# Pacing the last expert-weight transposes on TensorE against the scatter of routed rows

A Trainium2 kernel in raw Bass, reviewed for correctness before it was run.

## The reference

~~~python
import numpy as np
import jax
import jax.numpy as jnp
def _softmax(x, axis=-1):
    return jax.nn.softmax(x, axis=axis)
def _gelu(x):
    return jax.nn.gelu(x, approximate=True)
def _silu(x):
    return jax.nn.silu(x)
def _sigmoid(x):
    return jax.nn.sigmoid(x)
def _layernorm(x, axis=-1, eps=1e-05):
    m = jnp.mean(x, axis=axis, keepdims=True)
    v = jnp.var(x, axis=axis, keepdims=True)
    return (x - m) / jnp.sqrt(v + eps)
def _scatter_add(tgt, idx, src, axis=0):
    return tgt.at[idx].add(src)
def _segment_sum(src, seg, n):
    return jax.ops.segment_sum(src, seg, n)
kernel_name = 'mk_flamingo_gated_d2_seqx_r8_b286d2'
def setup_inputs(seed: int=0):
    np.random.seed(seed)
    _w = jnp.asarray
    def _rec_inputs():
        import jax
        import jax.numpy as jnp
        _rk = jax.random.key(seed)
        x = -0.0002928 + 1 * jax.random.normal(jax.random.fold_in(_rk, 1), (4, 256, 128), jnp.float32)
        _lenS = 256 - jax.random.randint(jax.random.fold_in(_rk, 7), (4,), 0, max(1, 256 // 4) + 1, jnp.int32)
        _lenS2 = 512 - jax.random.randint(jax.random.fold_in(_rk, 8), (4,), 0, max(1, 512 // 4) + 1, jnp.int32)
        _ctx_512P = jax.random.normal(jax.random.fold_in(_rk, 11), (4, 16, 64), jnp.float32)
        _ctx_512c = jax.random.dirichlet(jax.random.fold_in(_rk, 511), 0.3 * jnp.ones((16,), jnp.float32), (4, 512))
        _ctx_512t = jnp.einsum('bsk,bkd->bsd', _ctx_512c, _ctx_512P)
        _ctx_512t = _ctx_512t * jax.lax.rsqrt(jnp.mean(jnp.square(_ctx_512t)) + 1e-12) * 0.953939
        ctx_512 = 0.00222621 + 0.99962 * (_ctx_512t + 0.3 * jax.random.normal(jax.random.fold_in(_rk, 611), (4, 512, 64), jnp.float32))
        _g = jax.random.normal(jax.random.fold_in(_rk, 9001), (2, 2), jnp.float32)
        _g = jnp.sign(_g) * jnp.maximum(jnp.abs(_g), 1.0) + (_g == 0) * 1.0
        g_xattn = _g[0]
        g_ffn = _g[1]
        return (x, ctx_512, g_xattn, g_ffn)
    x, ctx_512, g_xattn, g_ffn = _rec_inputs()
    def _L0_xattn_setup():
        import jax, jax.numpy as jnp
        import numpy as np
        B, T, TC, C, CC, H = (2, 256, 64, 128, 64, 16)
        D = C // H
        def _heads(t):
            b, l, _ = t.shape
            return t.reshape(b, l, H, D).transpose(0, 2, 1, 3)
        key = jax.random.key(seed)
        ks = jax.random.split(key, 18)
        w = lambda k, i, o: jax.random.normal(k, (i, o), jnp.float32) / np.sqrt(i).astype(np.float32)
        return {'x': jax.random.normal(ks[0], (B, T, C), jnp.float32), 'cross_input': jax.random.normal(ks[1], (B, TC, CC), jnp.float32), 'Wk': w(ks[2], C, C), 'bk': jnp.zeros((C,), jnp.float32), 'Wq': w(ks[3], C, C), 'bq': jnp.zeros((C,), jnp.float32), 'Wv': w(ks[4], C, C), 'bv': jnp.zeros((C,), jnp.float32), 'Wck': w(ks[5], CC, C), 'bck': jnp.zeros((C,), jnp.float32), 'Wcq': w(ks[6], C, C), 'bcq': jnp.zeros((C,), jnp.float32), 'Wcv': w(ks[7], CC, C), 'bcv': jnp.zeros((C,), jnp.float32), 'Wp': w(ks[8], C, C), 'bp': jnp.zeros((C,), jnp.float32)}
    _L0_xattn_all = _L0_xattn_setup()
    _L0_xattn_in = {k: v for k, v in _L0_xattn_all.items() if k in ('Wk', 'bk', 'Wq', 'bq', 'Wv', 'bv', 'Wck', 'bck', 'Wcq', 'bcq', 'Wcv', 'bcv', 'Wp', 'bp')}
    del _L0_xattn_all
    def _L0_ffn_setup():
        import jax, jax.numpy as jnp
        import numpy as np
        TOP_K = 2
        CAPACITY_FACTOR = 1.25
        def _moe_forward(x, gate_w, wi_gate, wi_up, wo):
            B, S, D = x.shape
            E = wi_gate.shape[0]
            N = B * S
            capacity = max(int(N / E * CAPACITY_FACTOR), 1)
            x_flat = x.reshape(N, D)
            router_logits = x_flat @ gate_w.T
            router_probs = jax.nn.softmax(router_logits, axis=-1)
            top_k_probs, top_k_idx = jax.lax.top_k(router_probs, TOP_K)
            top_k_probs = top_k_probs / jnp.sum(top_k_probs, axis=-1, keepdims=True)
            out = jnp.zeros_like(x_flat)
            experts = jnp.arange(E, dtype=jnp.int32)
            for k in range(TOP_K):
                eid = top_k_idx[:, k]
                ew = top_k_probs[:, k]
                onehot = (eid[:, None] == experts[None, :]).astype(jnp.int32)
                pos_all = jnp.cumsum(onehot, axis=0) - 1
                pos = jnp.take_along_axis(pos_all, eid[:, None].astype(jnp.int32), axis=1)[:, 0]
                valid = pos < capacity
                pos_c = jnp.where(valid, pos, 0)
                disp = jnp.zeros((E, capacity, D), x_flat.dtype).at[eid, pos_c].add(jnp.where(valid[:, None], x_flat, 0.0))
                gate = jax.nn.silu(jnp.einsum('ecd,efd->ecf', disp, wi_gate))
                up = jnp.einsum('ecd,efd->ecf', disp, wi_up)
                expert_out = jnp.einsum('ecf,edf->ecd', gate * up, wo)
                tok_out = expert_out[eid, pos_c]
                out = out + jnp.where(valid[:, None], ew[:, None] * tok_out, 0.0)
            return out.reshape(B, S, D)
        key = jax.random.key(seed)
        k1, k2, k3, k4, k5 = jax.random.split(key, 5)
        B, S, D, F, E = (4, 256, 128, 512, 8)
        return {'x': jax.random.normal(k1, (B, S, D), dtype=jnp.float32), 'gate_w': jax.random.normal(k2, (E, D), dtype=jnp.float32) * 0.02, 'wi_gate': jax.random.normal(k3, (E, F, D), dtype=jnp.float32) * 0.02, 'wi_up': jax.random.normal(k4, (E, F, D), dtype=jnp.float32) * 0.02, 'wo': jax.random.normal(k5, (E, D, F), dtype=jnp.float32) * 0.02}
    _L0_ffn_all = _L0_ffn_setup()
    _L0_ffn_in = {k: v for k, v in _L0_ffn_all.items() if k in ('gate_w', 'wi_gate', 'wi_up', 'wo')}
    del _L0_ffn_all
    def _L1_xattn_setup():
        import jax, jax.numpy as jnp
        import numpy as np
        B, LQ, LK = (8, 256, 256)
        QD, KD, VD = (128, 64, 64)
        key = jax.random.key(seed)
        ks = jax.random.split(key, 9)
        s = 0.02
        return {'query': jax.random.normal(ks[0], (B, LQ, QD), jnp.float32), 'key': jax.random.normal(ks[1], (B, LK, KD), jnp.float32), 'value': jax.random.normal(ks[2], (B, LK, VD), jnp.float32), 'Wq': jax.random.normal(ks[3], (QD, QD), jnp.float32) * s, 'bq': jnp.zeros((QD,), jnp.float32), 'Wk': jax.random.normal(ks[4], (KD, QD), jnp.float32) * s, 'bk': jnp.zeros((QD,), jnp.float32), 'Wv': jax.random.normal(ks[5], (VD, QD), jnp.float32) * s, 'bv': jnp.zeros((QD,), jnp.float32)}
    _L1_xattn_all = _L1_xattn_setup()
    _L1_xattn_in = {k: v for k, v in _L1_xattn_all.items() if k in ('Wq', 'bq', 'Wk', 'bk', 'Wv', 'bv')}
    del _L1_xattn_all
    def _L1_ffn_setup():
        import jax, jax.numpy as jnp
        import numpy as np
        E = 8
        K = 2
        DIM = 128
        DFF = 256
        def _moe(x, Wg, bg, w1, w2):
            B, S, D = x.shape
            t = x.reshape(-1, D)
            logits = t @ Wg.T + bg
            probs = jax.nn.softmax(logits, axis=-1)
            topw, topi = jax.lax.top_k(probs, K)
            topw = topw / jnp.sum(topw, axis=-1, keepdims=True)
            combine = jnp.sum(jax.nn.one_hot(topi, E, dtype=t.dtype) * topw[..., None], axis=1)
            def body(acc, packed):
                w1e, w2e, ce = packed
                h = t @ w1e.T
                gate, up = jnp.split(h, 2, axis=-1)
                a = jax.nn.silu(gate) * up
                o = a @ w2e.T
                return (acc + ce[:, None] * o, None)
            out, _ = jax.lax.scan(body, jnp.zeros_like(t), (w1, w2, combine.T))
            return out.reshape(B, S, D)
        key = jax.random.key(seed)
        ks = jax.random.split(key, 5)
        B, S = (4, 256)
        x = jax.random.normal(ks[0], (B, S, DIM), dtype=jnp.float32)
        Wg = jax.random.normal(ks[1], (E, DIM), dtype=jnp.float32) * 0.02
        bg = jax.random.normal(ks[2], (E,), dtype=jnp.float32) * 0.02
        w1 = jax.random.normal(ks[3], (E, DFF, DIM), dtype=jnp.float32) * 0.02
        w2 = jax.random.normal(ks[4], (E, DIM, DFF // 2), dtype=jnp.float32) * 0.02
        return {'x': x, 'Wg': Wg, 'bg': bg, 'w1': w1, 'w2': w2}
    _L1_ffn_all = _L1_ffn_setup()
    _L1_ffn_in = {k: v for k, v in _L1_ffn_all.items() if k in ('Wg', 'bg', 'w1', 'w2')}
    del _L1_ffn_all
    return {'x': x, 'ctx_512': ctx_512, 'g_xattn': g_xattn, 'g_ffn': g_ffn, 'L0_xattn_Wk': _L0_xattn_in['Wk'], 'L0_xattn_bk': _L0_xattn_in['bk'], 'L0_xattn_Wq': _L0_xattn_in['Wq'], 'L0_xattn_bq': _L0_xattn_in['bq'], 'L0_xattn_Wv': _L0_xattn_in['Wv'], 'L0_xattn_bv': _L0_xattn_in['bv'], 'L0_xattn_Wck': _L0_xattn_in['Wck'], 'L0_xattn_bck': _L0_xattn_in['bck'], 'L0_xattn_Wcq': _L0_xattn_in['Wcq'], 'L0_xattn_bcq': _L0_xattn_in['bcq'], 'L0_xattn_Wcv': _L0_xattn_in['Wcv'], 'L0_xattn_bcv': _L0_xattn_in['bcv'], 'L0_xattn_Wp': _L0_xattn_in['Wp'], 'L0_xattn_bp': _L0_xattn_in['bp'], 'L0_ffn_gate_w': _L0_ffn_in['gate_w'], 'L0_ffn_wi_gate': _L0_ffn_in['wi_gate'], 'L0_ffn_wi_up': _L0_ffn_in['wi_up'], 'L0_ffn_wo': _L0_ffn_in['wo'], 'L1_xattn_Wq': _L1_xattn_in['Wq'], 'L1_xattn_bq': _L1_xattn_in['bq'], 'L1_xattn_Wk': _L1_xattn_in['Wk'], 'L1_xattn_bk': _L1_xattn_in['bk'], 'L1_xattn_Wv': _L1_xattn_in['Wv'], 'L1_xattn_bv': _L1_xattn_in['bv'], 'L1_ffn_Wg': _L1_ffn_in['Wg'], 'L1_ffn_bg': _L1_ffn_in['bg'], 'L1_ffn_w1': _L1_ffn_in['w1'], 'L1_ffn_w2': _L1_ffn_in['w2']}
def reference(x, ctx_512, g_xattn, g_ffn, L0_xattn_Wk, L0_xattn_bk, L0_xattn_Wq, L0_xattn_bq, L0_xattn_Wv, L0_xattn_bv, L0_xattn_Wck, L0_xattn_bck, L0_xattn_Wcq, L0_xattn_bcq, L0_xattn_Wcv, L0_xattn_bcv, L0_xattn_Wp, L0_xattn_bp, L0_ffn_gate_w, L0_ffn_wi_gate, L0_ffn_wi_up, L0_ffn_wo, L1_xattn_Wq, L1_xattn_bq, L1_xattn_Wk, L1_xattn_bk, L1_xattn_Wv, L1_xattn_bv, L1_ffn_Wg, L1_ffn_bg, L1_ffn_w1, L1_ffn_w2):
    import jax
    import jax.numpy as jnp
    def _L0_xattn_ref(x, cross_input, Wk, bk, Wq, bq, Wv, bv, Wck, bck, Wcq, bcq, Wcv, bcv, Wp, bp):
        import jax, jax.numpy as jnp
        import numpy as np
        B, T, TC, C, CC, H = (2, 256, 64, 128, 64, 16)
        D = C // H
        def _heads(t):
            b, l, _ = t.shape
            return t.reshape(b, l, H, D).transpose(0, 2, 1, 3)
        scale = np.float32(1.0 / np.sqrt(D))
        q = _heads(x @ Wq + bq)
        k = _heads(x @ Wk + bk)
        v = _heads(x @ Wv + bv)
        att = jnp.einsum('bhqd,bhkd->bhqk', q, k) * scale
        causal = jnp.tril(jnp.ones((T, T), bool))
        att = jnp.where(causal[None, None], att, -jnp.inf)
        y = jnp.einsum('bhqk,bhkd->bhqd', jax.nn.softmax(att, axis=-1), v)
        qc = _heads(x @ Wcq + bcq)
        kc = _heads(cross_input @ Wck + bck)
        vc = _heads(cross_input @ Wcv + bcv)
        attc = jnp.einsum('bhqd,bhkd->bhqk', qc, kc) * scale
        y = y + jnp.einsum('bhqk,bhkd->bhqd', jax.nn.softmax(attc, axis=-1), vc)
        y = y.transpose(0, 2, 1, 3).reshape(x.shape[0], T, C)
        return y @ Wp + bp
    def _L0_ffn_ref(x, gate_w, wi_gate, wi_up, wo):
        import jax, jax.numpy as jnp
        import numpy as np
        TOP_K = 2
        CAPACITY_FACTOR = 1.25
        def _moe_forward(x, gate_w, wi_gate, wi_up, wo):
            B, S, D = x.shape
            E = wi_gate.shape[0]
            N = B * S
            capacity = max(int(N / E * CAPACITY_FACTOR), 1)
            x_flat = x.reshape(N, D)
            router_logits = x_flat @ gate_w.T
            router_probs = jax.nn.softmax(router_logits, axis=-1)
            top_k_probs, top_k_idx = jax.lax.top_k(router_probs, TOP_K)
            top_k_probs = top_k_probs / jnp.sum(top_k_probs, axis=-1, keepdims=True)
            out = jnp.zeros_like(x_flat)
            experts = jnp.arange(E, dtype=jnp.int32)
            for k in range(TOP_K):
                eid = top_k_idx[:, k]
                ew = top_k_probs[:, k]
                onehot = (eid[:, None] == experts[None, :]).astype(jnp.int32)
                pos_all = jnp.cumsum(onehot, axis=0) - 1
                pos = jnp.take_along_axis(pos_all, eid[:, None].astype(jnp.int32), axis=1)[:, 0]
                valid = pos < capacity
                pos_c = jnp.where(valid, pos, 0)
                disp = jnp.zeros((E, capacity, D), x_flat.dtype).at[eid, pos_c].add(jnp.where(valid[:, None], x_flat, 0.0))
                gate = jax.nn.silu(jnp.einsum('ecd,efd->ecf', disp, wi_gate))
                up = jnp.einsum('ecd,efd->ecf', disp, wi_up)
                expert_out = jnp.einsum('ecf,edf->ecd', gate * up, wo)
                tok_out = expert_out[eid, pos_c]
                out = out + jnp.where(valid[:, None], ew[:, None] * tok_out, 0.0)
            return out.reshape(B, S, D)
        return _moe_forward(x, gate_w, wi_gate, wi_up, wo)
    def _L1_xattn_ref(query, key, value, Wq, bq, Wk, bk, Wv, bv):
        import jax, jax.numpy as jnp
        import numpy as np
        B, LQ, LK = (8, 256, 256)
        QD, KD, VD = (128, 64, 64)
        q = jnp.einsum('bld,de->ble', query, Wq) + bq
        k = jnp.einsum('bld,de->ble', key, Wk) + bk
        v = jnp.einsum('bld,de->ble', value, Wv) + bv
        scores = jnp.einsum('bqe,bke->bqk', q, k)
        attn = jax.nn.softmax(scores, axis=-1)
        out = jnp.einsum('bqk,bke->bqe', attn, v)
        return out
    def _L1_ffn_ref(x, Wg, bg, w1, w2):
        import jax, jax.numpy as jnp
        import numpy as np
        E = 8
        K = 2
        DIM = 128
        DFF = 256
        def _moe(x, Wg, bg, w1, w2):
            B, S, D = x.shape
            t = x.reshape(-1, D)
            logits = t @ Wg.T + bg
            probs = jax.nn.softmax(logits, axis=-1)
            topw, topi = jax.lax.top_k(probs, K)
            topw = topw / jnp.sum(topw, axis=-1, keepdims=True)
            combine = jnp.sum(jax.nn.one_hot(topi, E, dtype=t.dtype) * topw[..., None], axis=1)
            def body(acc, packed):
                w1e, w2e, ce = packed
                h = t @ w1e.T
                gate, up = jnp.split(h, 2, axis=-1)
                a = jax.nn.silu(gate) * up
                o = a @ w2e.T
                return (acc + ce[:, None] * o, None)
            out, _ = jax.lax.scan(body, jnp.zeros_like(t), (w1, w2, combine.T))
            return out.reshape(B, S, D)
        return _moe(x, Wg, bg, w1, w2)
    x = x + jnp.tanh(g_xattn[0]) * _L0_xattn_ref(_layernorm(x, axis=-1), ctx_512, L0_xattn_Wk, L0_xattn_bk, L0_xattn_Wq, L0_xattn_bq, L0_xattn_Wv, L0_xattn_bv, L0_xattn_Wck, L0_xattn_bck, L0_xattn_Wcq, L0_xattn_bcq, L0_xattn_Wcv, L0_xattn_bcv, L0_xattn_Wp, L0_xattn_bp)
    x = x + jnp.tanh(g_ffn[0]) * _L0_ffn_ref(_layernorm(x, axis=-1), L0_ffn_gate_w, L0_ffn_wi_gate, L0_ffn_wi_up, L0_ffn_wo)
    x = x + jnp.tanh(g_xattn[1]) * _L1_xattn_ref(_layernorm(x, axis=-1), ctx_512, ctx_512, L1_xattn_Wq, L1_xattn_bq, L1_xattn_Wk, L1_xattn_bk, L1_xattn_Wv, L1_xattn_bv)
    x = x + jnp.tanh(g_ffn[1]) * _L1_ffn_ref(_layernorm(x, axis=-1), L1_ffn_Wg, L1_ffn_bg, L1_ffn_w1, L1_ffn_w2)
    return x
_drawn_inputs = setup_inputs
def setup_inputs(seed=0):
    import zlib
    import numpy as np
    out = dict(_drawn_inputs(seed))
    spreads = {'g_ffn': (-1.0, 0.6),
     'L0_xattn_bk': (0.0, 0.8),
     'L0_xattn_bq': (0.0, 0.561),
     'L0_xattn_bv': (0.0, 0.1),
     'L0_xattn_bck': (0.0, 0.8),
     'L0_xattn_bcq': (0.0, 0.506),
     'L0_xattn_bcv': (0.0, 0.1),
     'L0_xattn_bp': (0.0, 0.1),
     'L1_xattn_bq': (0.0, 0.8),
     'L1_xattn_bk': (0.0, 0.8),
     'L1_xattn_bv': (0.0, 0.1)}
    factors = {'L0_ffn_gate_w': 8.0,
     'L0_ffn_wi_gate': 8.0,
     'L0_ffn_wi_up': 8.0,
     'L0_ffn_wo': 8.0,
     'L1_xattn_Wq': 4.823,
     'L1_xattn_Wk': 4.96,
     'L1_ffn_Wg': 8.0,
     'L1_ffn_bg': 8.0,
     'L1_ffn_w1': 8.0,
     'L1_ffn_w2': 8.0}
    for name, (base, spread) in spreads.items():
        noise = np.random.default_rng([zlib.crc32(name.encode()), seed]).standard_normal(out[name].shape)
        drawn = base * np.exp(spread * noise) if base else spread * noise
        out[name] = jnp.asarray(drawn.astype(out[name].dtype))
    for name, factor in factors.items():
        out[name] = (out[name] * factor).astype(out[name].dtype)
    return out
~~~

## The kernel before

This version passed the check below.

Parts that the change does not touch are left out, as marked.

~~~python
from contextlib import ExitStack
import concourse.bass as bass
from concourse import mybir
F32 = mybir.dt.float32
BF16 = mybir.dt.bfloat16
U32 = mybir.dt.uint32
ALU = mybir.AluOpType
ACT = mybir.ActivationFunctionType
AX = mybir.AxisListType
P = 128
BANK = 512
EPS = 1e-5
CAPACITY_FACTOR = 1.25
NEG = -1.0e30
Q_PART = (0, 0, 0, 1, 1, 2)
K_PART = (0, 1, 2, 0, 1, 0)
B_Q, B_CQ, B_K = range(3)
def flamingo_gated_kernel(nc, a, out):
    B, S, D = a["x"].shape
    SC, DC = a["ctx_512"].shape[1:]
    H = 16
    HD = D // H
    SCALE = float(HD) ** -0.5
    NT = B * S // P
    QT = S // P
    NC = B * SC // P
    CT = SC // P
    TOK = B * S
    E = a["L0_ffn_gate_w"].shape[0]
    NF0 = a["L0_ffn_wi_gate"].shape[1] // P
    NF1 = a["L1_ffn_w1"].shape[1] // 2 // P
    CAPACITY = max(int(TOK / E * CAPACITY_FACTOR), 1)
    assert D == P and QT == 2 and CT == 4 and NF1 == 1 and NF0 == 4 and E == 8 and HD == 8
    PAIR, PAR = H // 2, 2
    NPROD = len(Q_PART)
    GROUP = 64 // HD
    M_ROW = NPROD
    QW = 2 * S
    KW = S + SC
    XW = QW + KW
    HA = HD + 1
    QUAD = 4
    ZW = 4 * (D + 1)
    NPT = 2 * 3 * QUAD
    P_BATCHES = 3
    S2_BANK, S2_RING = 4, 3
    ctx = ExitStack()
    with ctx:
        def sb(name, shape, dt=F32):
            return ctx.enter_context(nc.sbuf_tensor(name, shape, dt))
        def sem(name):
            return ctx.enter_context(nc.semaphore(name))
# ... lines 53 to 101 left out
        N_P_PARTS = P_BATCHES * 3 * XW // (2 * BANK)
        N_P_MORE = NPT - 2 * (2 * XW // BANK) - N_P_PARTS
# ... lines 104 to 135 left out
        EW = 3 * NF0 * P
        N_SPARE = 2
        assert KW * PAIR // 2 == 2 * EW
        SLOTS = 2 * CAPACITY
        NST = 3
        ST_ROWS = (P, P, SLOTS - 2 * P)
        assert 0 < ST_ROWS[2] <= P and SLOTS % 64 == 0
        HALF = D // 2
        assert ST_ROWS[2] == HALF
        ZROWS = E * SLOTS
        rows_in = nc.dram_tensor("rows_in", [ZROWS, D + 1], F32, kind="Internal").ap()
        rows_back = nc.dram_tensor("rows_back", [2 * TOK, D], F32, kind="Internal").ap()
# ... lines 148 to 169 left out
        AFTER_HH = 2 * NF0 * SLOTS
# ... lines 171 to 185 left out
        psum = ctx.enter_context(nc.psum_tensor("psum", [P, 8 * BANK], F32))
# ... lines 187 to 193 left out
        wide_in = sem("wide_in")
        in_late = sem("in_late")
        consts = sem("consts")
        zero_in = sem("zero_in")
        pad_in = [sem(f"pad_in{n}") for n in range(B)]
        perm_in = sem("perm_in")
        tanh_in = sem("tanh_in")
        stats_in = [sem(f"stats_in{i}") for i in range(4)]
        rstd_in = [sem(f"rstd_in{i}") for i in range(4)]
        h_in = [sem(f"h_in{i}") for i in range(4)]
        job_done = sem("job_done")
        job_act = sem("job_act")
        high_act = sem("high_act")
        rest_in = sem("rest_in")
        mid_in = sem("mid_in")
        parts_in = sem("parts_in")
        early_in = sem("early_in")
        self_in = sem("self_in")
        cat_in = [sem(f"cat_in{n}") for n in range(B)]
        s1_full = sem("s1_full")
        s1_free = sem("s1_free")
        split_in = sem("split_in")
        mrow_in = [sem(f"mrow_in{n}") for n in range(2 * B)]
        s2_full = sem("s2_full")
        p_in = sem("p_in")
        masked = sem("masked")
        pv_done = sem("pv_done")
        ot_in = sem("ot_in")
        o_full = sem("o_full")
        o_clear = sem("o_clear")
        y_tail = sem("y_tail")
        rec_in = sem("rec_in")
        y_in = sem("y_in")
        xb_in = sem("xb_in")
        yt_full = sem("yt_full")
        yt_in = sem("yt_in")
        gw_in = sem("gw_in")
        proj_full = sem("proj_full")
        x1_in = sem("x1_in")
        x3_in = sem("x3_in")
        x4_in = sem("x4_in")
        ht_full = [sem(f"ht_full{i}") for i in range(4)]
        ht_act = [sem(f"ht_act{i}") for i in range(4)]
        ht_dve = [sem(f"ht_dve{i}") for i in range(4)]
        lg_full = [sem(f"lg_full{i}") for i in range(2)]
        gap_in = [sem(f"gap_in{i}") for i in range(2)]
        e_gap_in = [sem(f"e_gap_in{i}") for i in range(2)]
        pick_in = sem("pick_in")
        zeroed = sem("zeroed")
        put_in = sem("put_in")
        back_in = sem("back_in")
        put_out = sem("put_out")
        xs_in = [sem(f"xs_in{e}") for e in range(E)]
        xt_full = sem("xt_full")
        xt_in = sem("xt_in")
        eo_out = [sem(f"eo_out{i}") for i in range(2)]
        got_in = [sem(f"got_in{s}") for s in range(2)]
        count_full = sem("count_full")
        raw_in = [sem(f"raw_in{e}") for e in range(E)]
        raw1_in = sem("raw1_in")
        tr_full = [sem(f"tr_full{i}") for i in range(2)]
        wt_in = [sem(f"wt_in{i}") for i in range(2)]
        gu_full = [sem(f"gu_full{i}") for i in range(2)]
        sg_in = [sem(f"sg_in{i}") for i in range(2)]
        hh_in = [sem(f"hh_in{i}") for i in range(2)]
        dn_full = [sem(f"dn_full{i}") for i in range(2)]
        dn_taken = [sem(f"dn_taken{i}") for i in range(2)]
        kv1_full = sem("kv1_full")
        kv1_act = sem("kv1_act")
        q1_full = sem("q1_full")
        q1_act = sem("q1_act")
        sc1_full = sem("sc1_full")
        nm1_in = sem("nm1_in")
        p1_in = sem("p1_in")
        p1t_full = sem("p1t_full")
        p1t_in = sem("p1t_in")
        o1_full = sem("o1_full")
        stored = sem("stored")
        dve_step = sem("dve_step")
        act_step = sem("act_step")
        pool_step = sem("pool_step")
        def linker(eng, s):
            count = [0]
            def link(ins):
                count[0] += 1
                ins.then_inc(s, 1)
                eng.wait_ge(s, count[0])
            return link
        assert NC // 4 == B
        jobs = [(kind, 0) for kind in ("ct", "ck", "xt", "bias", "q", "k")]
        for b in range(1, B):
            jobs += [(kind, b) for kind in ("xt", "ct", "q", "k", "ck")]
        N_FIRST = len(jobs) - 5
        for b in range(B):
            jobs += [("v", b), ("cv", b)]
        jobs.append(("bv", 0))
        JOB_RING = (4, 5, 6)
        job_bank = [j % 8 if j < N_FIRST else JOB_RING[(j - N_FIRST) % len(JOB_RING)] for j in range(len(jobs))]
        N_TO_MIX = len(jobs) - N_FIRST
        def job_at(kind, index):
            return jobs.index((kind, index))
        def taken_count(j):
            return j + 1
        def wait_taken(eng, j):
            eng.wait_ge(job_act, taken_count(j))
        NPART = 2 * B
        PP = PAIR // 2
        def units_of(part):
            first = PP * (part % 2)
            cross = [("cross", part, t, pair) for t in range(QT) for pair in range(first, first + PP)]
            late = [("late", part, 1, g) for g in range(first // 2, (first + PP) // 2)]
            early = [("early", part, 0, first // 4)]
            if part == 0:
                return cross + late + early
            return late[:1] + cross[:PP] + early + cross[PP:] + late[1:]
        TURN_LAG = 2
        N1 = len(units_of(0))
        pass1 = []
        for n in range(NPART):
            u = units_of(n)
            if n:
                u.insert(TURN_LAG, ("turn", n - 1))
            pass1 += u
        turn_at = {u[1]: i for i, u in enumerate(pass1) if u[0] == "turn"}
        turn_at[NPART - 1] = len(pass1)
        split_after = {b: max(i for i, u in enumerate(pass1) if u[0] != "turn" and u[1] == b)
                       for b in range(NPART)}
        LEAD = N1 + 7
        def pass1_before(step):
            return min(len(pass1), LEAD + -(-step * (N1 + 1) // (3 * PP)))
        NHEAD = B * H
        def q_cols(kind):
            return kind * S
        def k_cols(kind):
            return kind * S
        NHT = TOK // BANK
        TPH = BANK // P
        EARLY = 3 * QT
        EARLY_AT = dict(rows=81, project=83, turn=89, router=91, count=94)
        def groups_of(i):
            return {0: ((0, 2), (2, 4), (4, 8)), 1: ((0, EARLY), (EARLY, 8))}.get(i, ((0, 4), (4, 8)))
        def expert_weights(e):
            return [a["L0_ffn_wi_gate"][e].rearrange("(n f) d -> f n d", f=P),
                    a["L0_ffn_wi_up"][e].rearrange("(n f) d -> f n d", f=P),
                    a["L0_ffn_wo"][e].rearrange("d (n f) -> d n f", f=P)]
        block = ctx.enter_context(nc.Block())
        O_BANK = 7
        TAKE_AT = 9
        N_ZERO = 2
        FAR = 1.0e6
        N_CONSTS = 13
        DOWN_AFTER = 1
        KV1_BANK = [2, 3, 4, 5] * 2
        N_IN_LATE = 10
        N_IN_WCK, N_IN_WQ, N_IN_W = 2, 6, 7
        UNITS1 = [(s, e) for s in range(NHT) for e in range(E)]
        CHOOSE_AFTER, WEIGH_AFTER = 2, 3
        HALF_AFTER = 1
        DN_BANK = [6, 7, 1, 0]
        W_BANK = [4, 5]
        WEIGH_AT = 12
        def taken_after(i):
            return 0 if i < WEIGH_AFTER else min(i, 2 * (i - WEIGH_AFTER) + 1)
        LG_BANK = [(1, 3), (0,)]
        COUNT_BANK = [0, 7]
        GW_AT = 2 * P
        RSTD_AFTER, RSTD_PUT = 3 * H + 2 * QUAD - 1, 8
        def every(cat, b, r):
            return cat[r:P:GROUP, b]
        def lay_out_q(b):
            for r in range(NPROD):
                yield every(qcat, b, r), parts[:, b, Q_PART[r], 0:QW]
        def lay_out_k(b, first, end):
            for r in range(NPROD):
                yield every(kcat, b, r)[:, :, first:end], parts[:, b, K_PART[r], QW + first:QW + end]
        SPLIT_DVE = 2
        SPLIT_POOL = 1
        def wait_laid(eng, b):
            eng.wait_ge(cat_in[b], 16 * 2 * NPROD)
            if b == 0:
                eng.wait_ge(self_in, 16 * NPROD)
        NG = NHEAD // QUAD
        STEPS = 3 * QUAD // 2
        TURN_AT, TURN_TAIL = 4, 1
        ROUNDS_AT = ((0,), (1, 2), (3,), (4,), (5,), ())
        TAIL = NG - 5
        assert pass1_before(STEPS * (TAIL + 2)) == len(pass1)
        TURN_BANK = 3
        LAST_TURN = STEPS * (TAIL + 2) + 1
        O_BANKS = (O_BANK, 2)
        def o_bank(n):
            return O_BANKS[max(n - TAIL, 0) % 2]
        s2_place, ot_place = {}, {}
        for step in range(STEPS * (NG + 1)):
            if step < STEPS * NG:
                for par in range(PAR):
                    s2_place[2 * step + par] = len(s2_place) + len(ot_place)
            if step % STEPS == TURN_AT and 2 * STEPS <= step < (TAIL + 2) * STEPS:
                ot_place[step // STEPS - 2] = len(s2_place) + len(ot_place)
        def s2_bank(place):
            return bank(S2_BANK + place % S2_RING)
        def unit_of(head, part):
            return 6 * (head // 2) + 2 * part + head % 2
        @block.sync
        def _(sp):
            x_in, c_in = a["x"].rearrange("b (t p) d -> p (b t) d", p=P), a["ctx_512"].rearrange("b (t p) d -> p (b t) d", p=P)
            sp.dma_start(x_sb[:, 0:QT, :], x_in[:, 0:QT, :]).then_inc(in_x[0], 16)
            sp.dma_start(c_sb[:, 0:CT, :], c_in[:, 0:CT, :]).then_inc(in_ctx[0], 16)
            for w, name in ((w_q, "Wq"), (w_cq, "Wcq"), (w_k, "Wk")):
                sp.dma_start(w[:, :], a["L0_xattn_" + name]).then_inc(in_wq, 16)
            sp.dma_start(x_sb[:, QT:NT, :], x_in[:, QT:NT, :]).then_inc(in_x[1], 16)
            sp.dma_start(c_sb[:, CT:NC, :], c_in[:, CT:NC, :]).then_inc(in_ctx[1], 16)
            def pad(b):
                for r in (M_ROW, M_ROW + 1):
                    sp.dma_start(every(kcat, b, r), ones_b[:, :]).then_inc(pad_in[b], 16)
                    sp.dma_start(every(qcat, b, r), zeros[:, 0:QW // 2].bitcast(BF16)).then_inc(pad_in[b], 16)
            def lay_out_batch(b):
                sp.wait_ge(parts_in, b + 1)
                for q, k in zip(lay_out_q(b), lay_out_k(b, 0, KW)):
                    for dst, src in (q, k):
                        sp.dma_start(dst, src).then_inc(cat_in[b], 16)
            sp.wait_ge(zero_in, 2)
            pad(0)
            sp.wait_ge(early_in, 1)
            for dst, src in lay_out_k(0, S, KW):
                sp.dma_start(dst, src).then_inc(cat_in[0], 16)
            sp.wait_ge(early_in, 2)
            for dst, src in lay_out_q(0):
                sp.dma_start(dst, src).then_inc(cat_in[0], 16)
            sp.wait_ge(parts_in, 1)
            for dst, src in lay_out_k(0, 0, S):
                sp.dma_start(dst, src).then_inc(self_in, 16)
            count = [0]
            def load(dst, src):
                sp.dma_start(dst, src).then_inc(in_late, 16)
                count[0] += 1
            def load_late():
                load(b_p[:, :], a["L0_xattn_bp"].partition_broadcast(P))
                load(gw_rows[:, 0, :], a["L0_ffn_gate_w"])
                load(gw_rows[:, 1, :], a["L1_ffn_Wg"])
                load(b_g[:, :], a["L1_ffn_bg"].partition_broadcast(P))
                load(w1_q[:, :], a["L1_xattn_Wq"])
                load(b1_row[:, :], a["L1_xattn_bq"].unsqueeze(0))
                for w, n in ((w1_k, "k"), (w1_v, "v")):
                    load(w[0:DC, :], a["L1_xattn_W" + n])
                    load(w[DC:DC + 1, :], a["L1_xattn_b" + n].unsqueeze(0))
                assert count[0] == N_IN_LATE, count[0]
            def load_experts(b):
                if b < 3:
                    sp.wait_ge(s2_full, 3 * H * (b + 1))
                for e in (2 * b, 2 * b + 1):
                    for m, w in enumerate(expert_weights(e)):
                        sp.dma_start(raw[e][:, m, :, :], w).then_inc(raw_in[e], 16)
            lay_out_batch(1)
            pad(1)
            pad(2)
            zero_rows = [(rows_in, ZW), (rows_back, 4 * D)]
            for n in range(NPART):
                sp.wait_ge(s1_free, turn_at[n] + 1)
                for par in range(PAR):
                    r = 3 * PP * 2 * par
                    first = 64 * par + M_ROW
                    dst = qcat[first:first + 2 * GROUP + 1:GROUP, n // 2]
                    if n % 2 == 0 and par == 0:
                        sp.wait_ge(pad_in[n // 2], 16 * 4)
                    sp.dma_start(dst[:, PP * (n % 2):PP * (n % 2 + 1), :],
                                 nmax_t[r:r + 3 * PP * 2, n % 2, :]).then_inc(mrow_in[n], 16)
                if n == 0:
                    lay_out_batch(2)
                if n == 1:
                    load_late()
                    pad(3)
                    lay_out_batch(3)
                if n in (2, 3):
                    for rows, w in zero_rows[n - 2:n - 1]:
                        n_each = rows.shape[0] * rows.shape[1] // P // w
                        sp.dma_start(rows.rearrange("r d -> (r d)").rearrange("(p m w) -> p m w", p=P, w=w),
                                     zeros[:, 0:w].unsqueeze(1).to_broadcast([P, n_each, w])).then_inc(zeroed, 16)
                if n >= 4 and n % 2 == 0:
                    load_experts(n // 2 - 2)
            load_experts(2)
            sp.wait_ge(pv_done, NG)
            load_experts(3)
            sp.wait_ge(put_out, 16 * 2 * NT)
            for e in range(E):
                first = e * SLOTS
                sp.dma_start(xs[:, e, 0:2, :], rows_in[first:first + 2 * P, :].rearrange("(p t) d -> p t d", t=2))\
                    .then_inc(xs_in[e], 16)
                sp.dma_start(xs[0:ST_ROWS[2], e, 2, :], rows_in[first + 2 * P:first + SLOTS, :]).then_inc(xs_in[e], 16)
            w1 = a["L1_ffn_w1"].rearrange("e (m p) d -> m p e d", m=2)
            raw1_of = [w1[0], w1[1], a["L1_ffn_w2"].rearrange("e d f -> d e f")]
            sp.wait_ge(tr_full[0], 3 * E)
            for m in range(3):
                sp.dma_start(raw1[:, :, m, :], raw1_of[m]).then_inc(raw1_in, 16)
            for i in range(2):
                sp.wait_ge(eo_out[i], 16 * 3 * (E // 2))
            back = rows_back.rearrange("(k t p) d -> k p t d", k=2, p=P)
            for s in range(NHT):
                half = slice(s * TPH, (s + 1) * TPH)
                for k in range(2):
                    sp.dma_start(got[:, k, half, :], back[k, :, half, :]).then_inc(got_in[s], 16)
            out_v = out.rearrange("b (t p) d -> p (b t) d", p=P)
            for s in range(NHT):
                sp.wait_ge(x4_in, s + 1)
                sp.dma_start(out_v[:, s * TPH:(s + 1) * TPH, :], x_sb[:, s * TPH:(s + 1) * TPH, :]).then_inc(stored, 16)
            sp.wait_ge(stored, 16 * NHT)
        @block.gpsimd
        def _(pool):
            link = linker(pool, pool_step)
            made = [0]
            def const(ins):
                made[0] += 1
                ins.then_inc(consts, 1)
                pool.wait_ge(consts, made[0])
            link(pool.memset(ident[:, :], 0.0))
            const(pool.affine_select(out=ident[:, :], in_=ident[:, :], pattern=[[-1, P]], compare_op=ALU.not_equal,
                                     fill=1.0, base=0, channel_multiplier=1))
            const(pool.memset(half_neg[:, :], -0.5))
            const(pool.memset(c_t[DC:DC + 1, 0:SC], 1.0))
            pool.memset(ones_b[:, :], 1.0).then_inc(zero_in, 1)
            def rstd_group(i, first, end):
# ... lines 515 to 600 left out
            def put(t, k):
                pool.indirect_dma_start(out=rows_in[0:E * SLOTS, :],
                                        out_offset=bass.IndirectOffsetOnAxis(ap=put_at[:, k, t:t + 1], axis=0),
                                        in_=h_rows[:, t, :], in_offset=None, bounds_check=E * SLOTS - 1,
                                        oob_is_err=False).then_inc(put_out, 16)
            pool.wait_ge(zeroed, 16 * N_ZERO)
            pool.wait_ge(put_in, 1)
# ... lines 608 to 799 left out
        def _(dve):
# ... lines 801 to 900 left out
            def divide_last(n):
                dve.wait_ge(o_full, n + 1)
                dve.wait_ge(y_in, min(n - 1, TAIL))
                turned = bank(TURN_BANK).rearrange("p (k h c) -> p k h c", k=2 * QT, h=QUAD)
                link(dve.reciprocal(o_rec[:, n % 2], turned[:, :, :, HD]))
                link(dve.tensor_tensor(o_n[:, n % 2], turned[:, :, :, 0:HD],
                                       o_rec[:, n % 2].unsqueeze(3).to_broadcast([P, 2 * QT, QUAD, HD]), ALU.mult))
                b, at = n // (H // QUAD), n % (H // QUAD) * QUAD * HD
# ... lines 909 to 1127 left out
        def _(pe):
# ... lines 1129 to 1290 left out
            ROUNDS = 2 + CT
# ... lines 1292 to 1333 left out
                    skip = max(d - first, 0)
                    ins = pe.matmul(dst[:, :, skip:n, :], ones_b[:, 0:P], pick_b[:, :, first + skip - d:end - d, :],
                                    start=False, stop=(d == end - 1), skip_group_check=True)
                ins.then_inc(count_full, 1)
            def route_early(step):
                if step == EARLY_AT["rows"]:
                    pe.wait_ge(s1_free, len(pass1) + 1)
                    turn_rows(y_sb, y_ready, yt_full, 0, 0, 4)
                    pe.wait_ge(in_late, 16 * N_IN_LATE)
                    for layer in range(2):
                        pe.transpose(bank(1)[:, GW_AT + layer * E:GW_AT + (layer + 1) * E], gw_rows[:, layer, :],
                                     ident[0:E, 0:E])
                    pe.transpose(bank(1)[:, GW_AT + 2 * E:GW_AT + 2 * E + 1], b1_row[:, :], ident[0:1, 0:1])
                    turn_rows(y_sb, y_ready, yt_full, 1, 4, EARLY)
                elif step == EARLY_AT["project"]:
                    project_rows(1, 0, 0, 0, 4)
                    pe.wait_ge(gw_in, 1)
                    project_rows(2, 1, 2 * P, 4, EARLY)
                elif step == EARLY_AT["turn"]:
                    turn_rows(h_sb, h_ready, ht_full[1], 0, 0, 4)
                    turn_rows(h_sb, h_ready, ht_full[1], 1, 4, EARLY)
                elif step == EARLY_AT["router"]:
                    route_rows(2, LG_BANK[0][0], 0, EARLY)
                elif step == EARLY_AT["count"]:
                    count_rows(0, 0, EARLY)
            for step in range(STEPS * NG):
                n, k = step // STEPS, step % STEPS
                while done < pass1_before(step):
                    pass1_unit(done)
                    done += 1
                scores2(step)
                if n >= 1:
                    for r in ROUNDS_AT[k]:
                        values(n - 1, r)
                if step == LAST_TURN:
                    pe.wait_ge(s1_free, len(pass1))
                    turn_maxima(NPART - 1, 0)
                if n >= 2 and k == (TURN_AT if n < TAIL + 2 else TURN_TAIL):
                    turn_values(n - 2)
                route_early(step)
            for r in range(ROUNDS):
                values(NG - 1, r, range(0, 2))
            turn_values(NG - 2)
            for r in range(ROUNDS):
                values(NG - 1, r, range(2, QUAD))
            turn_values(NG - 1)
            pe.wait_ge(p_in, len(s2_place) + len(ot_place))
            def transpose_weights(e, j):
                k = 3 * e + j
                if j == 0:
                    pe.wait_ge(raw_in[e], 48)
                if k >= 2:
                    pe.wait_ge(wt_in[0], k - 1)
                for f in range(NF0):
                    ins = pe.transpose(bank(W_BANK[k % 2])[:, f * P:(f + 1) * P], raw[e][:, j, f, :], ident[:, :])
                ins.then_inc(tr_full[0], 1)
            turned = [0]
            def turn_weights(n):
                for i in range(n):
                    transpose_weights(turned[0] // 3, turned[0] % 3)
                    turned[0] += 1
            turn_rows(y_sb, y_ready, yt_full, 0, EARLY, NT)
            turn_weights(1)
            project_rows(3, 1, 0, EARLY, NT)
            turn_weights(5)
            def transpose_half(i, s):
                for t in range(TPH):
                    pe.wait_ge(h_in[i], s * TPH + t + 1)
                    ins = pe.transpose(bank(s)[:, t * P:(t + 1) * P], h_sb[:, s * TPH + t, :], ident[:, :])
                ins.then_inc(ht_full[i], 1)
            def transpose_h(i):
                for s in range(NHT):
                    transpose_half(i, s)
            def router():
                for t in range(NT):
                    pe.wait_ge((ht_act if t < TPH else ht_dve)[3], 1)
                    ins = pe.matmul(bank(LG_BANK[1][0])[:, t * E:(t + 1) * E], h_t[:, t * P:(t + 1) * P], gw_t[:, 1, :],
                                    start=True, stop=True)
                ins.then_inc(lg_full[1], 1)
            def routed_experts():
                def transpose_rows(e):
                    pe.wait_ge(xs_in[e], 16 * 2)
                    if e > 0:
                        pe.wait_ge(xt_in, e)
                    for t in range(NST):
                        m = ST_ROWS[t]
                        ins = pe.transpose(bank(7)[:, t * P:t * P + m], xs[0:m, e, t, 0:D], ident[0:m, 0:m])
                    ins.then_inc(xt_full, 1)
                def go_down(e):
                    pe.wait_ge(wt_in[0], 3 * (e + 1))
                    pe.wait_ge(hh_in[0], NF0 * (e + 1))
                    if e > 0:
                        pe.wait_ge(dn_taken[0], e)
                    for t in range(NST - 1):
                        for f in range(NF0):
                            pe.matmul(bank(6)[:, t * D:(t + 1) * D], hh[:, e % 2, f, t * P:(t + 1) * P],
                                      w_t[e][:, 2, f * P:(f + 1) * P], start=(f == 0), stop=(f == NF0 - 1))
                    for f in range(NF0):
                        for side in range(2):
                            first = f * P + side * HALF
                            ins = pe.matmul(bank(6)[side * HALF:(side + 1) * HALF, 2 * D:2 * D + HALF],
                                            hh[:, e % 2, f, 2 * P:SLOTS], w_t[e][:, 2, first:first + HALF],
                                            start=(f == 0), stop=(f == NF0 - 1), skip_group_check=True)
                    ins.then_inc(dn_full[0], 1)
                transpose_rows(0)
                for e in range(E):
                    for f in range(NF0):
                        i = NF0 * e + f
                        if f == 0:
                            pe.wait_ge(wt_in[0], 3 * e + 2)
                            pe.wait_ge(xt_in, e + 1)
                        if i == 1:
                            pe.wait_ge(wt_in[0], 3 * E)
                        if i >= 2:
                            pe.wait_ge(hh_in[0], i - 1)
                        for m in range(2):
                            ins = pe.matmul(bank(2 + 2 * (i % 2) + m)[:, 0:SLOTS], w_t[e][:, m, f * P:(f + 1) * P],
                                            xs_t[:, e % 2, :], start=True, stop=True)
                        ins.then_inc(gu_full[0], 1)
                        if f == DOWN_AFTER and e > 0:
                            go_down(e - 1)
                        if f == 2 and e + 1 < E:
                            transpose_rows(e + 1)
                go_down(E - 1)
            def dense_experts():
                transpose_half(3, 0)
                def go_down(n):
                    s, e = UNITS1[n]
                    pe.wait_ge(hh_in[1], n + 1)
                    if n >= 4:
                        pe.wait_ge(dn_taken[1], n - 3)
                    for t in range(TPH):
                        ins = pe.matmul(bank(DN_BANK[n % 4])[:, t * P:(t + 1) * P], hh1[:, n % 2, t * P:(t + 1) * P],
                                        w1_t[:, e, 2, :], start=True, stop=True)
                    ins.then_inc(dn_full[1], 1)
                for i, (s, e) in enumerate(UNITS1):
                    if e == 0:
                        pe.wait_ge([ht_act, ht_dve][s][3], 1)
                    if i == 1:
                        pe.wait_ge(x3_in, NT)
                    if i >= 2:
                        pe.wait_ge(hh_in[1], i - 1)
                    for m in range(2):
                        ins = pe.matmul(bank(2 + 2 * (i % 2) + m), w1_t[:, e, m, :],
                                        h_t[:, s * BANK:(s + 1) * BANK], start=True, stop=True)
                    ins.then_inc(gu_full[1], 1)
                    if i == HALF_AFTER:
                        transpose_half(3, 1)
                        router()
                    elif i == HALF_AFTER + 1:
                        for n in range(i):
                            go_down(n)
                    elif i > HALF_AFTER + 1:
                        go_down(i - 1)
                go_down(len(UNITS1) - 1)
            turn_rows(h_sb, h_ready, ht_full[1], 0, EARLY, NT)
            turn_weights(1)
            route_rows(3, LG_BANK[0][1], EARLY, NT)
            turn_weights(3)
            count_rows(1, EARLY, NT)
            turn_weights(3 * E - turned[0])
            routed_experts()
            def context(j):
                if j >= 4:
                    pe.wait_ge(kv1_act, j - 3)
                dst = bank(KV1_BANK[j])
                if j < B:
                    ins = pe.matmul(dst, w1_k[:, :], c_t[:, j * SC:(j + 1) * SC], start=True, stop=True)
                else:
                    for c in range(CT):
                        tok = (CT * (j - B) + c) * P
                        ins = pe.matmul(dst[:, c * P:(c + 1) * P], c_t[:, tok:tok + P], w1_v[:, :],
                                        start=True, stop=True)
                ins.then_inc(kv1_full, 1)
            for j in range(2 * B):
                context(j)
            pe.wait_ge(raw1_in, 16 * 3)
            pe.wait_ge(wt_in[0], 3 * E)
            for e in range(E):
                if e >= 2:
                    pe.wait_ge(wt_in[1], e - 1)
                for m in range(3):
                    ins = pe.transpose(bank(e % 2)[:, m * P:(m + 1) * P], raw1[:, e, m, :], ident[:, :])
                ins.then_inc(tr_full[1], 1)
            pe.wait_ge(wt_in[1], E)
            transpose_h(2)
            pe.wait_ge(kv1_act, 2 * B)
            for s in range(NHT):
                pe.wait_ge([ht_act, ht_dve][s][2], 1)
                pe.matmul(bank(4 + s), w1_q[:, :], h_t[:, s * BANK:(s + 1) * BANK],
                          start=True, stop=True).then_inc(q1_full, 1)
            def scores1(t):
                pe.wait_ge(q1_act, t // TPH + 1)
                if t >= 2:
                    pe.wait_ge(p1_in, t - 1)
                b = t // QT
                pe.matmul(bank(t % 2), q1_t[:, t // TPH, t % TPH * P:(t % TPH + 1) * P], k1_t[:, b * SC:(b + 1) * SC],
                          start=True, stop=True).then_inc(sc1_full, 1)
            def values1(t):
                pe.wait_ge(p1t_in, t + 1)
                if t < NHT:
                    pe.wait_ge(q1_act, t + 1)
                if t >= 2:
                    pe.wait_ge(x3_in, t - 1)
                for c in range(CT):
                    ins = pe.matmul(bank(4 + t % 2)[:, 0:D], p1_t[:, t % 2, c * P:(c + 1) * P], v1[:, CT * (t // QT) + c, :],
                                    start=(c == 0), stop=(c == CT - 1))
                ins.then_inc(o1_full, 1)
            scores1(0)
            for t in range(NT):
                if t + 1 < NT:
                    scores1(t + 1)
                pe.wait_ge(p1_in, t + 1)
                if t >= 2:
                    pe.wait_ge(p1t_in, t - 1)
                for c in range(CT):
                    ins = pe.transpose(bank(2 + t % 2)[:, c * P:(c + 1) * P], p1[:, t % 2, c * P:(c + 1) * P], ident[:, :])
                ins.then_inc(p1t_full, 1)
                if t >= 1:
                    values1(t - 1)
            values1(NT - 1)
            dense_experts()
_INS = ['x', 'ctx_512', 'g_xattn', 'g_ffn', 'L0_xattn_Wk', 'L0_xattn_bk', 'L0_xattn_Wq', 'L0_xattn_bq', 'L0_xattn_Wv',
        'L0_xattn_bv', 'L0_xattn_Wck', 'L0_xattn_bck', 'L0_xattn_Wcq', 'L0_xattn_bcq', 'L0_xattn_Wcv', 'L0_xattn_bcv',
        'L0_xattn_Wp', 'L0_xattn_bp', 'L0_ffn_gate_w', 'L0_ffn_wi_gate', 'L0_ffn_wi_up', 'L0_ffn_wo', 'L1_xattn_Wq',
        'L1_xattn_bq', 'L1_xattn_Wk', 'L1_xattn_bk', 'L1_xattn_Wv', 'L1_xattn_bv', 'L1_ffn_Wg', 'L1_ffn_bg',
        'L1_ffn_w1', 'L1_ffn_w2']
def kernel(**inputs):
    import numpy as _np
    import concourse.bacc as _bacc
    from concourse import mybir as _mybir
    from concourse.bass_utils import run_bass_kernel_spmd as _run
    nc = _bacc.Bacc("TRN2", target_bir_lowering=False, num_devices=1)
    arrays, aps = {}, {}
    for name in _INS:
        arr = _np.ascontiguousarray(inputs[name])
        arrays[f"in_{name}_dram"] = arr
        aps[name] = nc.dram_tensor(f"in_{name}_dram", arr.shape, _mybir.dt.from_np(arr.dtype),
                                   kind="ExternalInput").ap()
    out = nc.dram_tensor("out_0_dram", inputs["x"].shape, _mybir.dt.float32, kind="ExternalOutput").ap()
    flamingo_gated_kernel(nc, aps, out)
    r = _run(nc, [arrays], core_ids=[0])
    return r.results[0]["out_0_dram"]
~~~

## The change

TensorE finishes transposing the layer-0 expert weights before the scattered token rows have reached `rows_in` and come back through `xs`, so it idles just before the routed experts. The change holds back the last five of the 24 weight transposes. One is released when all but one of the row scatters are counted in `put_out`, and the other `HELD = 4` when all of them are. TensorE then has work close to the start of `routed_experts()`, and the transposes and their results are unchanged.

~~~diff
--- before.py
+++ after.py
@@ -350,8 +350,9 @@
         CHOOSE_AFTER, WEIGH_AFTER = 2, 3
         HALF_AFTER = 1
         DN_BANK = [6, 7, 1, 0]
         W_BANK = [4, 5]
+        HELD = 4
         WEIGH_AT = 12
         def taken_after(i):
             return 0 if i < WEIGH_AFTER else min(i, 2 * (i - WEIGH_AFTER) + 1)
         LG_BANK = [(1, 3), (0,)]
@@ -1490,9 +1491,13 @@
             turn_weights(1)
             route_rows(3, LG_BANK[0][1], EARLY, NT)
             turn_weights(3)
             count_rows(1, EARLY, NT)
-            turn_weights(3 * E - turned[0])
+            turn_weights(3 * E - HELD - 1 - turned[0])
+            pe.wait_ge(put_out, 16 * (2 * NT - 1))
+            turn_weights(1)
+            pe.wait_ge(put_out, 16 * 2 * NT)
+            turn_weights(HELD)
             routed_experts()
             def context(j):
                 if j >= 4:
                     pe.wait_ge(kv1_act, j - 3)
~~~

## The check

The check is the build for the chip, then a run in the instruction-level simulator with its race detector on. The run must end, and the outputs must be finite and agree with the reference within bounds. The ways it can end:

A. it passes
B. a data race: two accesses to the same memory (SBUF, PSUM or DRAM) that nothing orders, a PSUM bank conflict among them
C. a semaphore race: a wait that different increments can meet, or an increment or clear that is not ordered with a wait and can change what the wait sees
D. deadlock or hang: instructions wait on each other for ever, whether the build finds the cycle, the simulator stops, or the run times out
E. NaN or inf turns up in an output or on the way
F. wrong values: finite, but they differ from the reference by more than the check allows
G. a read of memory that was never written or still holds another tile's data, or an access out of bounds
H. the build refuses the kernel: no space, an operand or instruction that the hardware rules do not allow, or a check of the builder such as low-precision accumulation
I. the chip stops the program with an error

## The review, before the run

**Counts of the held work.** Before the changed lines, `turn_weights` has run 1 + 5 + 1 + 3 = 10 times. With E = 8, `3 * E - HELD - 1 - turned[0]` is 24 - 4 - 1 - 10 = 9, which brings the total to 19. One more gives 20 and `HELD` gives 24. Every (e, j) pair is still transposed once and in the same order, so `tr_full[0]` still ends at 24. The SP wait `sp.wait_ge(tr_full[0], 3 * E)` and the PE wait `pe.wait_ge(wt_in[0], 3 * E)` still find their totals.

**Banks.** The transposes still alternate over `W_BANK = [4, 5]` and wait `wt_in[0] >= k - 1` before a bank is used again. In `routed_experts`, unit i = 1 is the first to write banks 4 and 5, and it waits for all 24 evacuations. `transpose_rows` uses bank 7. No new bank sharing appears.

**Source data.** `raw[e]` is guarded by `pe.wait_ge(raw_in[e], 48)` at j = 0 of each expert. `load_experts(3)` precedes SP's wait on `put_out`, so the loads of experts 6 and 7 do not depend on the held work.

**Deadlock.** The scatters need `zeroed` and `put_in`. The late scatters also need the routing that follows `count_rows(1, EARLY, NT)`, which PE issues before either new wait. SP's wait for 24 transposes comes after the `xs` loads, so it closes no cycle. The open point is the evacuating engine's stream, which is not shown. If it took weight 20 or later before something that feeds `put_in`, it would hang. `WEIGH_AT = 12` is below 19, and routing is the critical path, so this looks unlikely.

**Semaphore `put_out`: the place that deserves the least trust.** The only increments in view are in `put(t, k)`, which issues an indirect DMA from Pool with `.then_inc(put_out, 16)`. There are 2 * NT = 16 of these, so the total is 256.

The old consumer is SP with `sp.wait_ge(put_out, 16 * 2 * NT)`. That waits for the full total and can only mean that every scatter has landed. The new second wait on PE uses the same 256 and is equally sound.

The new first wait is `pe.wait_ge(put_out, 16 * (2 * NT - 1))`, which is 240 of 256. Nothing visible orders the last two scatters. They come from one queue, and `put` has no wait on `put_out` between issues.

The Trainium skill's DMA page says each participating engine posts its own +1, that DMAs on one queue are not ordered in completion, and that two DMAs in flight on one semaphore can fill each other's count. So 240 can be met by puts 1 to 15, by any other fifteen, or by a mixture of partial counts. No definite set of increments satisfies this wait.

The PE transposes behind it read only `raw` and `ident`, so no data depends on the answer and the values would be right either way. A check on semaphores judges the wait itself, however.

The rest of the kernel avoids this pattern. `raw_in`, `xs_in`, `pad_in`, `mrow_in`, `cat_in` and `got_in` are split per item. `self_in` is kept apart from `cat_in[0]`. `eo_out` is split by parity. `in_late` and `zeroed` are awaited at their full counts. No other visible wait stops part-way through a group of DMAs already in flight.

The escape would be a wait in the omitted Pool code that holds the last put until the other fifteen have completed, or a checker that treats one Pool queue as first-in, first-out. Serialising scatters to distinct rows would cost their overlap, so the first is unlikely.

**Numerics, shapes, uninitialised reads.** Nothing changes. `xs` is still loaded after the full 256, and `transpose_rows` still waits on `xs_in[e]`.

Chances: A 0.22, B 0.02, C 0.68, D 0.05, E 0.005, F 0.01, G 0.005, H 0.005, I 0.005.

Forecast: C

## The result

The version failed with a semaphore race.

~~~text
SemaphoreRace: PE (I-4528) waits for semaphore $192 put_out >= 240, which can be met by Pool (I-542) (incremented it to 16), Pool (I-545) (incremented it to 32), Pool (I-548) (incremented it to 48), Pool (I-551) (incremented it to 64), Pool (I-554) (incremented it to 80), Pool (I-557) (incremented it to 96), Pool (I-560) (incremented it to 112), Pool (I-563) (incremented it to 128), Pool (I-570) (incremented it to 144), Pool (I-573) (incremented it to 160), Pool (I-576) (incremented it to 176), Pool (I-579) (incremented it to 192), Pool (I-583) (incremented it to 208), Pool (I-586) (incremented it to 224), Pool (I-589) (incremented it to 240) and also by Pool (I-545) (incremented it to 32), Pool (I-548) (incremented it to 48), Pool (I-551) (incremented it to 64), Pool (I-554) (incremented it to 80), Pool (I-557) (incremented it to 96), Pool (I-560) (incremented it to 112), Pool (I-563) (incremented it to 128), Pool (I-570) (incremented it to 144), Pool (I-573) (incremented it to 160), Pool (I-576) (incremented it to 176), Pool (I-579) (incremented it to 192), Pool (I-583) (incremented it to 208), Pool (I-586) (incremented it to 224), Pool (I-589) (incremented it to 240), Pool (I-592) (incremented it to 256): on hardware the wait may pass after either.
~~~

## The repair

A later version passed the same check. Against the failing version:

~~~diff
--- before.py
+++ after.py
@@ -1431,18 +1431,19 @@
                                       w_t[e][:, 2, f * P:(f + 1) * P], start=(f == 0), stop=(f == NF0 - 1))
                     for f in range(NF0):
                         for side in range(2):
                             first = f * P + side * HALF
                             ins = pe.matmul(bank(6)[side * HALF:(side + 1) * HALF, 2 * D:2 * D + HALF],
                                             hh[:, e % 2, f, 2 * P:SLOTS], w_t[e][:, 2, first:first + HALF],
                                             start=(f == 0), stop=(f == NF0 - 1), skip_group_check=True)
                     ins.then_inc(dn_full[0], 1)
                 transpose_rows(0)
+                turn_weights(1)
                 for e in range(E):
                     for f in range(NF0):
                         i = NF0 * e + f
                         if f == 0:
                             pe.wait_ge(wt_in[0], 3 * e + 2)
                             pe.wait_ge(xt_in, e + 1)
                         if i == 1:
                             pe.wait_ge(wt_in[0], 3 * E)
                         if i >= 2:
@@ -1486,23 +1487,21 @@
                             go_down(n)
                     elif i > HALF_AFTER + 1:
                         go_down(i - 1)
                 go_down(len(UNITS1) - 1)
             turn_rows(h_sb, h_ready, ht_full[1], 0, EARLY, NT)
             turn_weights(1)
             route_rows(3, LG_BANK[0][1], EARLY, NT)
             turn_weights(3)
             count_rows(1, EARLY, NT)
-            turn_weights(3 * E - HELD - 1 - turned[0])
-            pe.wait_ge(put_out, 16 * (2 * NT - 1))
-            turn_weights(1)
+            turn_weights(3 * E - HELD - turned[0])
             pe.wait_ge(put_out, 16 * 2 * NT)
-            turn_weights(HELD)
+            turn_weights(HELD - 1)
             routed_experts()
             def context(j):
                 if j >= 4:
                     pe.wait_ge(kv1_act, j - 3)
                 dst = bank(KV1_BANK[j])
                 if j < B:
                     ins = pe.matmul(dst, w1_k[:, :], c_t[:, j * SC:(j + 1) * SC], start=True, stop=True)
                 else:
                     for c in range(CT):
~~~

## Which parts matter

Each of these was run through the same check:

- only the part of the repair at lines 1440 to 1440 (from `for e in range(E):`) of the failing version: was refused by the build ("IndexError: list index out of range /   line 1501, in _: routed_experts() /   line 1440, in routed_experts: turn_weights(1)")
- only the part of the repair at lines 1495 to 1499 (from `turn_weights(3 * E - HELD - 1 - turned[0])`) of the failing version: deadlocked ("DeadlockException: Deadlock detected! / simulate(): machine quiescent with 30 timeline(s) still parked — deadlock: /   core 0 I-1314: parked on SemWait { wait: SyncWait { sync_type: semaphore, id: 217, ant_name: Some("tr_full0"), wait_mode: sem_ge_imm, wait_value: Some(24), wait_reg: None }, receive_overhead_ns: 8 }")

## Why

The fault is the wait `pe.wait_ge(put_out, 16 * (2 * NT - 1))`. With NT = 8, it asks for 240 of a final 256.

`put_out` is raised by `put(t, k)`, which issues one indirect DMA from Pool per call with `.then_inc(put_out, 16)`. The tool's message lists sixteen Pool instructions, I-542 to I-592, which matches 2 * NT = 16. Nothing visible in `put` waits for one scatter to complete before the next is issued.

A wait for 240 can be met by any fifteen increments of 16. The message gives two sets that suffice. One is the first fifteen, I-542 to I-589. The other is the last fifteen, I-545 to I-592, which leaves out the first scatter and takes in the last. The checker therefore finds no order between the completions of the first and the last scatter, so the wait does not say which scatters have landed. The next wait, `pe.wait_ge(put_out, 16 * 2 * NT)`, has no such choice: 256 needs all sixteen. SP waits for the same value, and neither wait is named in the message.

The repair acts in two places. In the main PE stream it deletes the wait for 240 and keeps the wait for 256. That deletion removes the fault. It is a cure, because no remaining visible wait on `put_out` stops short of the total. The deleted wait only paced the work: the transposes behind it read `raw` and `ident`, and the version before ran them with no wait on `put_out` at all and passed.

The other edits move transposes around, and they have to be taken together. Ten are done before these lines. The failing version then ran 9 + 1 + 4, making 24. The repair runs 10, waits for 256, runs `HELD - 1` = 3 to reach 23, and runs the last one by `turn_weights(1)` after `transpose_rows(0)` inside `routed_experts`.

The runs of parts show this bookkeeping:

- With only the added `turn_weights(1)`, all 24 are already turned. The call asks for expert 24 // 3 = 8, and the lists hold indices 0 to 7. By code order `raw_in[e]` is the first list indexed, and the build stops with the IndexError. That run never reached a check of the semaphore.
- With only the main-stream part, 23 transposes are issued. In SP's code, `sp.wait_ge(tr_full[0], 3 * E)` comes after the `xs` loads. In PE's code, `pe.wait_ge(wt_in[0], 3 * E)` comes at i == 1 in `routed_experts`. The first cannot be met, because no instruction issues the 24th transpose; nor can the second, if `wt_in[0]` counts evacuated transposes as its uses suggest (its increments are not shown). The message shows a wait for `tr_full0` >= 24 parked. Which engine owns I-1314 is not shown.

So neither part passes alone. The placement of the 24th transpose has nothing to do with the semaphore race; it only completes the new split.

By the code, the smallest repair is to delete the one wait for 240 and leave 9, 1 and 4 as they are, which still totals 24 (not run).

The evidence does not settle whether the checker would also have named other sets of fifteen, or what the omitted Pool lines do between scatters beyond not ordering these two. The part that deadlocked printed no race, but it did not finish, so it proves little on that point.

## On a chip

On a chip the wait could pass after a different fifteen scatters, or on partial counts: the Trainium skill's page "DMA: Bandwidth & Descriptors" says DMAs in flight that share a semaphore can fill each other's count. By the code no wrong data would follow here, because the transposes behind the wait do not read the scattered rows and `xs` is loaded only after SP's wait for 256; only the pacing would vary. This was not run on a chip.

## The review in hindsight

The review was right. The deciding step was to test the new wait on its own against its producers: sixteen increments of 16, a wait for 240, and "`put` has no wait on `put_out` between issues". It concluded that "No definite set of increments satisfies this wait", which is what the message says with two sets of fifteen. It also kept apart the harmless data and the ambiguous wait ("A check on semaphores judges the wait itself, however"), so the absence of a data hazard did not lead it to a pass.

One phrase was narrower than the fault. "Nothing visible orders the last two scatters" points at the final pair, while the tool's second set swaps the first scatter for the last. Every scatter that can still be in flight counts, and the review's next sentences, with "any other fifteen", cover that.

Its count of 19, 20 and 24 transposes was also sound, and the two runs of parts show how little slack that count has.

## What to carry to other kernels

When a change adds a wait on a semaphore that several DMAs raise, compare the value with the total of all the increments that can be issued before the wait passes, later DMAs from another engine included. A value below the total is safe only if something orders the completions, and issue from one queue does not. The check refused the wait here although it only paced work and no data depended on it; waiting for the full count or giving the DMAs separate semaphores are the forms to consider. When counted work is split over several places, add up the pieces again, since one too many indexed past a list here and one too few left a wait for the total parked in a deadlock.
